# A change to a kernel

A Trainium2 kernel in raw Bass. Each change is traced through the code before it is run; then its result is given, and at the end why.

## The inputs

The reference program's inputs, by name, type and shape:

~~~text
x: float32 [3327, 256]
adj: int32 [3327, 3327]
L0_gnn_W: float32 [256, 256]
L0_gnn_r: float32 [512, 1]
L0_ffn_gate_w: float32 [256, 8]
L0_ffn_gate_b: float32 [8]
L0_ffn_W1: float32 [8, 256, 512]
L0_ffn_b1: float32 [8, 512]
L0_ffn_W2: float32 [8, 512, 256]
L0_ffn_b2: float32 [8, 256]
L1_gnn_weight: float32 [256, 256]
L1_gnn_weight_u: float32 [4, 64, 1]
L1_gnn_weight_v: float32 [4, 64, 1]
L1_gnn_bias: float32 [1, 256]
L1_gnn_proj_w: float32 [256, 256]
L1_gnn_proj_b: float32 [256]
L1_ffn_Wr: float32 [256, 8]
L1_ffn_br: float32 [8]
L1_ffn_ln_g: float32 [8, 256]
L1_ffn_ln_b: float32 [8, 256]
L1_ffn_W1: float32 [8, 256, 1024]
L1_ffn_b1: float32 [8, 1024]
L1_ffn_W2: float32 [8, 1024, 256]
L1_ffn_b2: float32 [8, 256]
~~~

## The kernel

This version passes the check below. Parts that the changes do not touch are left out, as marked.

~~~python
from contextlib import ExitStack
import concourse.bass as bass
from concourse import mybir
ALU = mybir.AluOpType
ACT = mybir.ActivationFunctionType
F32 = mybir.dt.float32
BF16 = mybir.dt.bfloat16
U8 = mybir.dt.uint8
I8 = mybir.dt.int8
U32 = mybir.dt.uint32
F8 = mybir.dt.float8e4
F8W = mybir.dt.float8e5
I32 = mybir.dt.int32
AXX = mybir.AxisListType.X
P = 128
NODES = 3327
T = 26
NP = T * P
D = 256
KC = D // P
VW = 260
E = 8
EPS = 1e-5
SLOPE = 0.2
PAIRS = T // 2
RUN_TILES = 2 * T + E - 1
SLOT_TILES = RUN_TILES
assert RUN_TILES % 4 == 3
MASK_AT = 0
MASK_WORDS = NP * T // 4
V_AT = MASK_AT + MASK_WORDS
WORK_AT = V_AT + T * VW
ARENA = 44184
# ... lines 34 to 39 stand in the diff
    def __init__(self, heads, bins, width):
        self.H = heads
        self.HD = D // heads
        self.B = bins
        self.W = width
        self.NQ = 3 if heads > 1 else 2
        self.blocks = NP // width
        self.tail = NP - self.blocks * width
# ... lines 48 to 50 left out
def program(nc, x_in, adjT, w0T, w0, r0, w1, w1T, uv1, proj_wT, bias1, proj_b1,
# ... lines 52 to 54 left out
    with ctx:
        def sb(name, shape, dt=F32):
            return ctx.enter_context(nc.sbuf_tensor(name, shape, dt))
        def sem(name):
            held.append(nc.alloc_semaphore(name=name))
            return held[-1]
        held = []
        def hand_over():
            got, ones_ = list(held), list(start_at_one)
            held.clear()
            start_at_one.clear()
            return got, ones_
        bank = [ctx.enter_context(nc.psum_tensor(f"bank{i}", [P, 512], F32)) for i in range(8)]
        X = sb("X", [P, T * D])
        arena = sb("arena", [P, ARENA])
        def words(start, n):
            return arena[:, start:start + n]
        mask = words(MASK_AT, MASK_WORDS).bitcast(U8)
        V = words(V_AT, T * VW)
        ident = sb("ident", [P, P])
        zeros = sb("zeros", [P, 512], BF16)
        bin_no = sb("bin_no", [P, 64])
        stats = sb("stats", [P, T * 6])
        mv = sb("mv", [P, T * 3])
        rstd = sb("rstd", [P, T])
        s_all = sb("s_all", [P, 2 * 4 * T])
        reach = sb("reach", [P, 8])
        reach_all = sb("reach_all", [P, 8])
        bin_w = sb("bin_w", [P, 4])
        s_min = sb("s_min", [P, 4])
        top_add = sb("top_add", [P, 4])
        edges = sb("edges", [P, 128])
        found = sb("found", [P, 4 * T])
        m_row = sb("m_row", [P, 4 * T])
        q_cols = sb("q_cols", [P, 3 * 4 * T])
        d_all = sb("d_all", [P, 4 * T])
# ... lines 91 to 94 left out
        earlier = sb("earlier", [P, P], BF16)
# ... lines 96 to 98 left out
        ones_t = sb("ones_t", [P, T])
# ... lines 100 to 104 left out
        den = sb("den", [P, 16])
        rden = sb("rden", [P, 16])
# ... lines 107 to 113 stand in the diff
                             x_in[g * PAIRS * P:(g + 1) * PAIRS * P, :].rearrange("(t p) d -> p t d", p=P)
                             ).then_inc(x_loaded, 16)
        spare_clean = sem("spare_clean")
        xe_clean = sem("xe_clean")
        id_zero = sem("id_zero")
        tri_base = sem("tri_base")
        def constants_gpsimd(pool):
            pool.memset(ident[:, :], 0.0).then_inc(id_zero, 1)
# ... lines 122 to 138 left out
            pool.memset(ones_t[:, :], 1.0).then_inc(const_ready, 1)
            pool.iota(row_id[:, :], [[P, T]], base=1, channel_multiplier=1,
                      allow_small_or_imprecise_dtypes=True).then_inc(const_ready, 1)
# ... lines 142 to 164 stand in the diff
                H, B = L.H, L.B
                k = WORK_AT
                self.w_cols = H * L.HD + 2 * H
                self.wmat = words(k, KC * self.w_cols)
                k += KC * self.w_cols
                self.wT = words(k, KC * D)
# ... lines 171 to 190 stand in the diff
                k += 8
                self.best = words(k, 1)
                k += 1
                self.qt = words(k, L.NQ * P)
# ... lines 195 to 205 stand in the diff
                    self.live = [words(k + s * H * L.W // 4, H * L.W // 4).bitcast(U8) for s in range(2)]
                    k += 2 * H * L.W // 4
# ... lines 208 to 213 stand in the diff
                    self.exp_bank = [bank[4 + h] for h in range(4)]
# ... lines 215 to 219 left out
                self.stat = sem(tag + "stat")
# ... lines 221 to 226 left out
                self.reach_part = sem(tag + "reach_part")
# ... lines 228 to 242 left out
                self.bin_steps = sem(tag + "bin_steps")
# ... lines 244 to 249 stand in the diff
                self.exps = sem(tag + "exps")
                self.qt_ready = sem(tag + "qt_ready")
                self.qt_copied = sem(tag + "qt_copied")
                self.q_stored = sem(tag + "q_stored")
# ... lines 254 to 256 left out
                self.rows_loaded = [sem(f"{tag}rows_loaded{s}") for s in range(2)]
                self.rows_free = [sem(f"{tag}rows_free{s}") for s in range(2)]
                self.prob_ready = [sem(f"{tag}prob_ready{s}") for s in range(self.slots)]
# ... lines 260 to 268 left out
                self.out_ready = sem(tag + "out_ready")
                self.x_added = sem(tag + "x_added")
# ... lines 271 to 307 left out
            def values_vector(self, v):
                L, H = self.L, self.L.H
# ... lines 310 to 324 left out
                def norm(i, s):
                    t = 2 * i + s
                    v.wait_ge(self.tp_ready[s], i + 1)
                    v.tensor_scalar(self.xn[s], X[:, at(t * D, D)], mv[:, at(t, 1)], rstd[:, at(t, 1)],
                                    ALU.subtract, ALU.mult).then_inc(self.xn_ready[s], 1)
                def keep(i, s):
# ... lines 331 to 333 left out
                    if H > 1:
                        v.tensor_copy(V[:, at(t * VW, VW)].rearrange("p (h n) -> p h n", n=65)[:, :, 0:64],
                                      vb[:, 0:D].rearrange("p (h n) -> p h n", n=64))
                        v.tensor_tensor(X[:, at(t * D, D)], X[:, at(t * D, D)], self.pbias[:, 0:D],
                                        ALU.add).then_inc(self.pb, 1)
                        v.wait_ge(self.pb, t + 2)
                        v.tensor_tensor(X[:, at(t * D, D)], bank[5 + s][:, 0:D], X[:, at(t * D, D)], ALU.add)
                    else:
                        v.tensor_copy(V[:, at(t * VW, D)], vb[:, 0:D])
                    v.tensor_copy(s_cols[:, at(t, 1), :], vb[:, D:D + 2 * H].rearrange("p (o q) -> p o q", o=1)
# ... lines 344 to 353 stand in the diff
                layer_norm_sqrt(a, self)
                with a.Fori(0, PAIRS) as i:
# ... lines 356 to 359 left out
            def values_tensor(self, pe):
                L, H = self.L, self.L.H
# ... lines 362 to 452 left out
            def own_row_tensor(self, pe):
                HT = self.L.H * T
# ... lines 455 to 457 left out
            def own_row_scalar(self, a):
                HT = self.L.H * T
                a.wait_ge(self.own_turned, 1)
                a.copy(self.own, bank[0][0:HT, 0:P]).then_inc(self.own_copied, 1)
            def own_row_sync(self, sp):
                HT = self.L.H * T
# ... lines 464 to 466 left out
            def reach_tensor(self, pe):
                H2 = 2 * self.L.H
                pe.wait_ge(self.reach_part, 2)
                pe.transpose(bank[7][0:H2, 0:P], reach[:, 0:H2], ident[:, :]).then_inc(self.reach_turned, 1)
# ... lines 471 to 474 left out
            def count_pairs(self, eng, body):
                with eng.Fori(0, PAIRS // 2) as g:
                    for half in range(2):
                        body(2 * g + half, g, half)
# ... lines 479 to 485 stand in the diff
                               ).then_inc(self.conv_a[s], 1)
# ... lines 487 to 493 stand in the diff
                                      mask[:, at((2 * pair + s) * NP + self.CA, NP - self.CA)]
                                      ).then_inc(self.conv_v[s], 1)
                self.count_pairs(v, body)
            def count_tensor(self, pe):
                H, B = self.L.H, self.L.B
                HB = H * B
                per = 512 // HB
                nb = -(-T // per)
                pe.wait_ge(self.edge_ready, H)
# ... lines 503 to 515 left out
            def rows_vector(self, v):
                L, H, B = self.L, self.L.H, self.L.B
                HB, HT = H * B, H * T
# ... lines 519 to 550 left out
            def rows_scalar(self, a):
                HT = self.L.H * T
                a.activation(d_all[:, 0:HT], s_all[:, 0:HT], ACT.Exp, scale=SLOPE)
                a.wait_ge(self.m_steps, 4)
                a.activation(q_cols[:, HT:2 * HT], q_cols[:, HT:2 * HT], ACT.Exp).then_inc(self.exps, 1)
            def rows_tensor(self, pe):
                HT = self.L.H * T
                pe.wait_ge(self.exps, 1)
                pe.wait_ge(self.cpos_done, 1)
                for q in range(2):
                    pe.transpose(bank[q][0:HT, 0:P], q_cols[:, q * HT:(q + 1) * HT], ident[:, :]
                                 ).then_inc(self.qt_ready, 1)
            def rows_sync(self, sp):
                HT = self.L.H * T
                sp.wait_ge(self.qt_copied, 2)
# ... lines 566 to 571 stand in the diff
                        body(2 * bp + r, bp, r, self.nt)
                body(self.L.blocks, self.L.blocks // 2, 0, self.L.tail // P)
            def attend_sync(self, sp):
                L = self.L
                q_all = qd[0:L.NQ * L.H * T, :].rearrange("(r t) p -> r (t p)", t=T)
                def body(b, bp, r, nt):
                    sp.wait_ge(self.rows_free[r], bp + 1)
                    w = nt * P
                    sp.dma_start(self.rows[r].rearrange("p (q w) -> p q w", w=L.W)[:, :, 0:w],
                                 q_all[:, at(b * L.W, w)].partition_broadcast(P)).then_inc(self.rows_loaded[r], 16)
                self.each_block(sp, body)
            def attend_scalar(self, a):
                L, H = self.L, self.L.H
                def body(b, bp, r, nt):
# ... lines 586 to 594 left out
            def attend_vector(self, v):
                L, H, W = self.L, self.L.H, self.L.W
# ... lines 597 to 643 left out
            def attend_tensor(self, pe):
                L, H, W = self.L, self.L.H, self.L.W
                cols = H * (L.HD + 1)
                def body(b, bp, r, nt):
# ... lines 648 to 650 left out
                    with pe.Fori(0, PAIRS) as i:
                        for s in range(2):
                            c = 2 * i + s
                            pe.wait_ge(self.prob_ready[s], b * PAIRS + i + 1)
                            for n in range(nt):
                                for h in range(H):
                                    hw = L.HD + 1
                                    last = pe.matmul(bank[n][:, h * hw:(h + 1) * hw],
                                                     self.prob[s][:, h * W + n * P:h * W + (n + 1) * P],
                                                     V[:, at(c * VW + h * hw, hw)],
# ... lines 661 to 698 stand in the diff
                    v.wait_ge(self.b_done, b + 1)
                    for n in range(nt):
# ... lines 701 to 760 stand in the diff
                    sp.dma_start(xd[at(i * 2 * P, 2 * P), :].rearrange("(t p) d -> p t d", p=P),
                                 X[:, at(i * 2 * D, 2 * D)].rearrange("p (t d) -> p t d", d=D)
                                 ).then_inc(self.x_kept, 16)
                sp.wait_ge(self.x_kept, 16 * PAIRS)
        class Signed:
            W = 512
            NT = W // P
            BLOCKS = NP // W
            STEP = 4
            STEPS = T // STEP
            HC = 65
            KW = 3 * HC
# ... lines 773 to 811 left out
            def each_block(self, eng, body):
                with eng.Fori(0, self.BLOCKS // 2) as j:
                    for r in range(2):
                        body(j, r, self.NT)
                body(self.BLOCKS // 2, 0, self.NT // 2)
# ... lines 817 to 820 left out
                    def body(j, r, nt):
                        sp.wait_ge(self.row_used[r], h * (4 - r) + j + 1)
                        sp.dma_start(self.row[r][:, 0:nt * P],
                                     flat[at(((2 * H + h) * T) * P + (2 * j + r) * self.W, nt * P)]
                                     .partition_broadcast(P)).then_inc(self.row_loaded[r], 16)
# ... lines 826 to 1047 left out
        class Experts:
# ... lines 1049 to 1145 left out
                self.stat = sem(tag + "stat")
# ... lines 1147 to 1153 left out
                self.exps = sem(tag + "exps")
# ... lines 1155 to 1182 left out
            def route_sync(self, sp, gate_w, gate_b, b1m, w2m, total, ln):
# ... lines 1184 to 1205 left out
                if self.second_norm:
                    sp.dma_start(self.b1, b1m).then_inc(self.b_loaded, 16)
# ... lines 1208 to 1214 stand in the diff
                    n[0] += 1
                    ins.then_inc(r, 1)
                    v.wait_ge(r, n[0])
                scale = rstd[:, :]
                if self.second_norm:
# ... lines 1220 to 1222 left out
                    v.tensor_scalar(self.scale_x, self.scale_x, EPS, None, ALU.add).then_inc(self.var_ready, 1)
                    v.wait_ge(self.sd_ready, 2)
                    step(v.reciprocal(self.scale_x, self.scale_x))
                    scale = self.scale_x
# ... lines 1227 to 1360 left out
            def route_tensor(self, pe):
# ... lines 1362 to 1369 left out
                def logits_of(i, s):
                    pe.wait_ge(self.xt_ready[s], i + 2)
                    for k in range(KC):
# ... lines 1373 to 1378 stand in the diff
                        turn(i + s, 1 - s)
# ... lines 1380 to 1520 left out
            def tiles_vector(self, v):
                v.wait_ge(self.b_loaded, 32)
                def tile(i, s):
# ... lines 1524 to 1528 left out
                    v.tensor_tensor(self.ysum[s], bank[5 + s][:, 0:D], self.b2[:, at(e * D, D)], ALU.add
                                    ).then_inc(self.ysum_ready, 1)
# ... lines 1531 to 1547 stand in the diff
        def layer_norm_stats(v, sems, nth=1, done=False):
            if not done:
                with v.Fori(0, 2) as half:
                    for q in range(PAIRS):
                        t = half * PAIRS + q
                        v.bn_stats(stats[:, at(t * 6, 6)], X[:, at(t * D, D)]).then_inc(sems.stat, 1)
            v.wait_ge(sems.stat, T * nth)
# ... lines 1555 to 1575 left out
        A0 = Attention(L0, "a0_")
        a0_sems, a0_ones = hand_over()
        def give_ones(eng, sems):
            for free in sems:
                eng.sem_inc(free, 1)
        with nc.Block() as block:
            @block.sync
            def _(sp):
                loads_sync(sp)
                give_ones(sp, a0_ones[0::2])
            @block.scalar
            def _(a):
                A0.values_sync(a)
            @block.tensor
            def _(pe):
                give_ones(pe, a0_ones[1::2])
# ... lines 1592 to 1650 stand in the diff
            with nc.Block() as block:
                @block.sync
                def _(sp):
                    X_.route_sync(sp, gate_w, gate_b, b1m, w2m, totals[0], ln)
                @block.gpsimd
                def _(pool):
                    X_.route_gpsimd(pool)
                @block.vector
                def _(v):
                    X_.route_vector(v)
                @block.scalar
                def _(a):
                    X_.route_scalar(a)
                @block.tensor
                def _(pe):
                    X_.route_tensor(pe)
            with nc.Block() as block:
                @block.sync
                def _(sp):
                    give_ones(sp, next_ones)
                    X_.tiles_sync(sp, w1m, b1m, b2m)
                @block.gpsimd
                def _(pool):
                    X_.tiles_gpsimd(pool, totals)
                @block.vector
                def _(v):
                    X_.tiles_vector(v)
                @block.scalar
                def _(a):
                    X_.tiles_scalar(a)
                @block.tensor
                def _(pe):
                    X_.tiles_tensor(pe)
# ... lines 1684 to 1693 left out
            def _(sp):
                A1.back_load(sp, 0)
                give_ones(sp, q1_ones)
                A1.own_row_sync(sp)
            @block.vector
            def _(v):
                A1.back_vector(v)
                A1.values_vector(v)
                A1.reach_vector(v)
                A1.far_vector(v)
            @block.scalar
            def _(a):
                A1.back_load(a, 1)
                A1.values_sync(a)
                A1.values_scalar(a)
                A1.own_row_scalar(a)
            @block.tensor
            def _(pe):
                A1.values_tensor(pe)
                A1.reach_tensor(pe)
                A1.own_row_tensor(pe)
# ... lines 1715 to 1720 left out
            def _(sp):
                with sp.If(sp.value_load(is_far[0:1, 0:1], min_val=0, max_val=1) > 0):
                    A1.rows_sync(sp)
                    A1.attend_sync(sp)
                with sp.Else():
                    Q1.row_sync(sp)
                give_ones(sp, x1_ones)
            @block.vector
            def _(v):
                with v.If(v.value_load(is_far[0:1, 0:1], min_val=0, max_val=1) > 0):
                    A1.bins_vector(v)
                    A1.count_vector(v)
                    A1.rows_vector(v)
                    A1.attend_vector(v)
                with v.Else():
                    Q1.split_vector(v)
            @block.scalar
            def _(a):
                with a.If(a.value_load(is_far[0:1, 0:1], min_val=0, max_val=1) > 0):
                    A1.count_scalar(a)
                    A1.rows_scalar(a)
                    A1.attend_scalar(a)
                with a.Else():
                    Q1.sign_scalar(a)
            @block.tensor
            def _(pe):
                with pe.If(pe.value_load(is_far[0:1, 0:1], min_val=0, max_val=1) > 0):
                    A1.count_tensor(pe)
                    A1.rows_tensor(pe)
                    pe.wait_ge(A1.qt_copied, 2)
                    A1.attend_tensor(pe)
                with pe.Else():
                    Q1.products_tensor(pe)
# ... lines 1754 to 1764 left out
    adjT = np.zeros((NP, NP), np.int32)
    adjT[:NODES, :NODES] = np.asarray(adj).T
    for n in range(NODES, NP):
        adjT[n, n] = 1
# ... lines 1769 to 1802 left out
    qd = nc.dram_tensor("qd", (3 * 4 * T, P), F32, kind="Internal").ap()
    xd = nc.dram_tensor("xd", (NP + P, D), F32, kind="Internal").ap()
    xe = nc.dram_tensor("xe", (NP + P, D), F32, kind="Internal").ap()
    xs = nc.dram_tensor("xs", (NP + P, D), F32, kind="Internal").ap()
# ... lines 1807 to 1809 left out
~~~

## The check

Each version is built for the chip and then run in the instruction-level simulator with its race detector on. The run must end, and the outputs must be finite and agree with the reference within bounds. A version can fail by a data race, a semaphore race, a deadlock, NaN or inf, wrong values, a read of memory that it has not written, or a refusal by the build. The simulator fills memory that was never written with NaN and refuses most reads of bytes that still belong to an earlier tile. The race detector takes semaphore waits and drains, with what follows from them, as order. Queue order serves between TensorE's matmuls and transposes, except in the row-tile case below; on another engine it does not order a compute instruction's write after an earlier compute instruction's read, whatever the distance. It also counts as data races, when nothing orders them, two engines on one PSUM bank and 32-partition quadrant, reads included; two matmuls from different row tiles of one tiling mode into one bank and quadrant; and two Pool instructions in which different Q7 cores both read or both write the same 16 partitions, the cores being counted from each operand's start partition. A wait on an engine's compute instruction covers its earlier compute instructions. Most reads of SBUF or PSUM bytes last written under another tensor's name are refused, padding included.

## Change 1, to the kernel above

~~~diff
--- before.py
+++ after.py
@@ -34,6 +34,10 @@
 QUICK_REACH = 60.0
 STEEP = 2.0 ** 100
 QUICK_SPAN = 75.0
+IDLE_PRODUCTS = 32
+IN_VALUES = 6
+SIDES = (0, 12, T)
+GROUPS = ((0, 12), (12, 21), (21, T))
 def at(start, size):
     return bass.ds(start, size)
 class Layer:
@@ -107,7 +111,7 @@
         start_at_one = []
         x_loaded = sem("x_loaded")
         const_ready = sem("const_ready")
-        mask_loaded = [sem("mask_loaded0"), sem("mask_loaded1")]
+        mask_loaded = [sem(f"mask_loaded{k}") for k in range(3)]
         def loads_sync(sp):
             for g in range(2):
                 sp.dma_start(X[:, g * PAIRS * D:(g + 1) * PAIRS * D].rearrange("p (t d) -> p t d", d=D),
@@ -142,23 +146,30 @@
             pool.iota(spare_row[:, :], [[1, 1]], base=NP + 1, channel_multiplier=1,
                       allow_small_or_imprecise_dtypes=True).then_inc(const_ready, 1)
         CONSTS = 10
+        mask_ready = sem("mask_ready")
         def mask_loads_gpsimd(pool, weights_loaded):
             pool.wait_ge(weights_loaded, 48)
             pool.wait_ge(x_loaded, 32)
-            def load(pair, slot):
-                for half in range(2):
-                    c = 2 * pair + half
-                    pool.dma_start(mask[:, at(c * NP, NP)].rearrange("p (a n) -> p a n", a=2),
-                                   adjT[at(c * P, P), :].rearrange("p (a n) -> p a n", a=2)
-                                   ).then_inc(mask_loaded[slot], 16)
-            load(0, 0)
-            load(1, 1)
-            with pool.Fori(0, PAIRS // 2 - 1) as g:
-                for slot in range(2):
-                    pool.wait_ge(mask_loaded[slot], 32 * g + 32)
-                    load(2 * g + 2 + slot, slot)
-            pool.wait_ge(mask_loaded[0], 32 * 6)
-            load(PAIRS - 1, 0)
+            m8 = mask.rearrange("p (c n) -> p c n", c=T)
+            def load(k):
+                side, c = k // PAIRS, 2 * (k % PAIRS)
+                a, b = SIDES[side] * P, SIDES[side + 1] * P
+                if k >= 3:
+                    pool.wait_ge(mask_loaded[k % 3], 16 * (k // 3))
+                pool.dma_start(m8[:, c:c + 2, a:b],
+                               adjT[c * P:(c + 2) * P, a:b].rearrange("(c p) n -> p c n", p=P)
+                               ).then_inc(mask_loaded[k % 3], 16)
+            for k in range(2 * PAIRS):
+                load(k)
+        def first_shift(v, k):
+            w = words(MASK_AT, MASK_WORDS).bitcast(U32).rearrange("p (c w) -> p c w", c=T)[
+                :, 2 * k:2 * k + 2, 0:SIDES[1] * P // 4]
+            v.wait_ge(mask_loaded[k % 3], 16 * (k // 3 + 1))
+            v.tensor_scalar(w, w, 3, None, ALU.logical_shift_left).then_inc(mask_ready, 1)
+        def second_shift(v, c):
+            w = words(MASK_AT, MASK_WORDS).bitcast(U32)[
+                :, at(c * (NP // 4) + SIDES[1] * P // 4, (T - SIDES[1]) * P // 4)]
+            v.tensor_scalar(w, w, 3, None, ALU.logical_shift_left).then_inc(mask_ready, 1)
         class Attention:
             def __init__(self, L, tag):
                 self.L, self.tag = L, tag
@@ -171,20 +182,23 @@
                 k += KC * D
                 self.attn_vec = words(k, KC * 2 * H)
                 k += KC * 2 * H
-                self.proj = words(k, KC * D)
-                k += KC * D
-                self.pbias = words(k, 2 * D)
-                k += 2 * D
+                if H > 1:
+                    self.proj = words(k, KC * D)
+                    k += KC * D
+                    self.pbias = words(k, 2 * D)
+                    k += 2 * D
                 self.xn = [words(k + s * D, D) for s in range(2)]
                 k += 2 * D
                 self.xt = [words(k + s * D, D) for s in range(2)]
                 k += 2 * D
-                self.conv = [words(k + s * NP // 2, NP // 2).bitcast(BF16) for s in range(2)]
-                k += NP
+                if H > 1:
+                    self.conv = [words(k + s * NP // 2, NP // 2).bitcast(BF16) for s in range(2)]
+                    k += NP
                 self.above = words(k, T * H * B // 2).bitcast(BF16)
                 k += T * H * B // 2
-                self.cpos = words(k, T * H * B)
-                k += T * H * B
+                n_cpos = T * H * B if H > 1 else 12 * B
+                self.cpos = words(k, n_cpos)
+                k += n_cpos
                 self.ones_row = words(k, P)
                 k += P
                 self.diag = words(k, 8)
@@ -195,11 +209,12 @@
                 self.own = words(k, P)[0:L.H * T, :]
                 k += L.NQ * P
                 assert k <= ARENA, (tag, k)
-                k = WORK_AT
+                if H > 1:
+                    k = WORK_AT
                 RW = L.NQ * H * L.W
                 self.rows = [words(k + r * RW, RW) for r in range(2)]
                 k += 2 * RW
-                self.slots = 2 if H > 1 else 4
+                self.slots = 2 if H > 1 else self.RING
                 self.prob = [words(k + s * H * L.W, H * L.W) for s in range(self.slots)]
                 k += self.slots * H * L.W
                 if H > 1:
@@ -208,6 +223,8 @@
                 else:
                     self.attn_out = words(k, T * D)
                     k += T * D
+                    self.exp_spare = words(k, 1)
+                    k += 1
                 assert k <= ARENA, (tag, k)
                 self.nt = L.W // P
                 if H > 1:
@@ -244,6 +261,7 @@
                 self.edge_ready = sem(tag + "edge_ready")
                 self.above_ready = sem(tag + "above_ready")
                 self.cpos_done = sem(tag + "cpos_done")
+                self.counted = sem(tag + "counted")
                 self.found_done = sem(tag + "found_done")
                 self.top_done = sem(tag + "top_done")
                 self.m_steps = sem(tag + "m_steps")
@@ -344,10 +362,16 @@
                                   ).then_inc(self.vp_free[s], 1)
                 for s in range(2):
                     norm(0, s)
-                with v.Fori(0, PAIRS - 1) as i:
+                alone = PAIRS - 1 if H > 1 else PAIRS - 1 - IN_VALUES
+                with v.Fori(0, alone) as i:
                     for s in range(2):
                         norm(i + 1, s)
                         keep(i, s)
+                for i in range(alone, PAIRS - 1):
+                    for s in range(2):
+                        norm(i + 1, s)
+                        keep(i, s)
+                    first_shift(v, i - alone)
                 for s in range(2):
                     keep(PAIRS - 1, s)
             def values_scalar(self, a):
@@ -479,7 +503,6 @@
                 body(PAIRS - 1, PAIRS // 2, 0)
             def count_scalar(self, a):
                 def body(pair, g, half):
-                    a.wait_ge(mask_loaded[half], 32 * (g + 1))
                     for s in range(2):
                         a.wait_ge(self.conv_used[s], pair + 1)
                         a.copy(self.conv[s][:, 0:self.CA], mask[:, at((2 * pair + s) * NP, self.CA)]
@@ -487,7 +510,6 @@
                 self.count_pairs(a, body)
             def count_vector(self, v):
                 def body(pair, g, half):
-                    v.wait_ge(mask_loaded[half], 32 * (g + 1))
                     for s in range(2):
                         v.wait_ge(self.conv_used[s], pair + 1)
                         v.tensor_copy(self.conv[s][:, self.CA:NP],
@@ -566,6 +588,110 @@
                 sp.dma_start(qd[0:2 * HT, :].rearrange("(q r) p -> r q p", r=HT),
                              self.qt[0:HT, 0:2 * P].rearrange("r (q p) -> r q p", p=P)).then_inc(self.q_stored, 16)
                 sp.wait_ge(self.q_stored, 16)
+            def group_columns(self, g):
+                t0, t1 = GROUPS[g]
+                if g == 0:
+                    return [bank[5 + (t - t0) // 8][:, at((t - t0) % 8 * 64, 64)] for t in range(t0, t1)]
+                return [bank[3 + (t - t0) // 3][:, at(D + 1 + (t - t0) % 3 * 64, 64)] for t in range(t0, t1)]
+            def group_count(self, pe, g, c):
+                t0 = GROUPS[g][0]
+                for n, col in enumerate(self.group_columns(g)):
+                    a = c * NP + (t0 + n) * P
+                    last = pe.matmul(col, mask.bitcast(F8)[:, a:a + P],
+                                     self.above[:, at(c * self.L.B, self.L.B)],
+                                     start=False, stop=False, skip_group_check=True)
+                return last
+            def first_count_tensor(self, pe):
+                pe.wait_ge(self.edge_ready, 1)
+                for b in (5, 6):
+                    pe.matmul(bank[b][:, :], zeros[:, 0:P], zeros[:, :], start=True, stop=True)
+                pe.wait_ge(self.above_ready, 1)
+                for c in range(T):
+                    if c % 2 == 0:
+                        pe.wait_ge(mask_ready, c // 2 + 1)
+                    last = self.group_count(pe, 0, c)
+                last.then_inc(self.counted, 1)
+                pe.wait_ge(self.exps, 1)
+                t0, t1 = GROUPS[0]
+                for q in range(2):
+                    pe.transpose(bank[7][0:t1 - t0, q * P:(q + 1) * P], q_cols[:, q * T + t0:q * T + t1], ident[:, :]
+                                 ).then_inc(self.qt_ready, 1)
+            def group_found(self, v, g):
+                t0, t1 = GROUPS[g]
+                n, B = t1 - t0, self.L.B
+                per = 8 if g == 0 else 3
+                first = 5 if g == 0 else 3
+                at_ = 0 if g == 0 else D + 1
+                for b in range(-(-n // per)):
+                    w = min(per, n - b * per) * B
+                    v.tensor_scalar(self.cpos[:, b * per * B:b * per * B + w], bank[first + b][:, at_:at_ + w], 0.0,
+                                    None, ALU.is_gt).then_inc(self.cpos_done, 1)
+            CPOS = (2, 5, 7)
+            def group_rows(self, v, g):
+                t0, t1 = GROUPS[g]
+                n, B = t1 - t0, self.L.B
+                v.wait_ge(self.cpos_done, self.CPOS[g])
+                f, m, si = found[:, t0:t1], m_row[:, t0:t1], s_all[:, T + t0:T + t1]
+                v.tensor_reduce(f, self.cpos[:, 0:n * B].rearrange("p (t b) -> p t b", b=B), AXX, ALU.add
+                                ).then_inc(self.found_done, 1)
+                v.wait_ge(self.found_done, g + 1)
+                v.tensor_scalar(m, f, bin_w[:, 0:1], top_add[:, 0:1], ALU.mult, ALU.add).then_inc(self.top_done, 1)
+                v.wait_ge(self.top_done, g + 1)
+                v.tensor_tensor(m, si, m, ALU.add).then_inc(self.m_steps, 1)
+                v.wait_ge(self.m_steps, 4 * g + 1)
+                v.scalar_tensor_tensor(out=f, in0=m, scalar=SLOPE, in1=m, op0=ALU.mult, op1=ALU.max
+                                       ).then_inc(self.m_steps, 1)
+                v.wait_ge(self.m_steps, 4 * g + 2)
+                v.tensor_tensor(q_cols[:, t0:t1], si, f, ALU.subtract).then_inc(self.m_steps, 1)
+                v.scalar_tensor_tensor(out=q_cols[:, T + t0:T + t1], in0=si, scalar=SLOPE, in1=f,
+                                       op0=ALU.mult, op1=ALU.subtract).then_inc(self.m_steps, 1)
+            def first_rows_vector(self, v):
+                for k in range(IN_VALUES, PAIRS):
+                    first_shift(v, k)
+                v.wait_ge(self.counted, 1)
+                self.group_found(v, 0)
+                self.group_rows(v, 0)
+                t0, t1 = GROUPS[0]
+                for q in range(2):
+                    v.wait_ge(self.qt_ready, q + 1)
+                    v.tensor_copy(self.qt[0:t1 - t0, q * P:(q + 1) * P], bank[7][0:t1 - t0, q * P:(q + 1) * P]
+                                  ).then_inc(self.qt_copied, 1)
+            def group_scalar(self, a, g):
+                t0, t1 = GROUPS[g]
+                a.wait_ge(self.m_steps, 4 * g + 4)
+                a.activation(q_cols[:, T + t0:T + t1], q_cols[:, T + t0:T + t1], ACT.Exp).then_inc(self.exps, 1)
+            def first_rows_scalar(self, a):
+                a.wait_ge(self.reach_part, 2)
+                a.activation(d_all[:, 0:T], s_all[:, 0:T], ACT.Exp, scale=SLOPE)
+                self.group_scalar(a, 0)
+            def group_sync(self, sp, g):
+                t0, t1 = GROUPS[g]
+                if g == 0:
+                    sp.wait_ge(self.qt_copied, 2)
+                    sp.dma_start(qd[0:2 * T, :].rearrange("(q r) p -> r q p", r=T)[t0:t1],
+                                 self.qt[0:t1 - t0, 0:2 * P].rearrange("r (q p) -> r q p", p=P)
+                                 ).then_inc(self.q_stored, 16)
+                    sp.wait_ge(self.q_stored, 16)
+                    return
+                sp.wait_ge(self.exps, g + 1)
+                for q in range(2):
+                    sp.dma_start(qd[q * T + t0:q * T + t1, :].rearrange("t p -> p t"),
+                                 q_cols[:, q * T + t0:q * T + t1], allow_slow_non_contiguous=True
+                                 ).then_inc(self.q_stored, 16)
+                sp.wait_ge(self.q_stored, 16 + 32 * g)
+            def single_sync(self, sp):
+                L = self.L
+                q_all = qd[0:2 * T, :].rearrange("(r t) p -> r (t p)", t=T)
+                self.group_sync(sp, 0)
+                for b in range(L.blocks + 1):
+                    r, w = b % 2, L.W if b < L.blocks else L.tail
+                    if b == 4:
+                        self.group_sync(sp, 1)
+                    if b == 7:
+                        self.group_sync(sp, 2)
+                    sp.wait_ge(self.rows_free[r], b // 2 + 1)
+                    sp.dma_start(self.rows[r].rearrange("p (q w) -> p q w", w=L.W)[:, :, 0:w],
+                                 q_all[:, b * L.W:b * L.W + w].partition_broadcast(P)).then_inc(self.rows_loaded[r], 16)
             def each_block(self, eng, body):
                 with eng.Fori(0, self.L.blocks // 2) as bp:
                     for r in range(2):
@@ -661,38 +787,72 @@
                                                      start=False, stop=False, skip_group_check=True)
                             last.then_inc(self.prob_used[s], 1)
                 self.each_block(pe, body)
+            RING = 8
             def each_chunk(self, eng, body):
-                with eng.Fori(0, T // 4) as i:
-                    for q in range(4):
-                        body(4 * i + q, q, i)
-                for q in range(T % 4):
-                    body(T // 4 * 4 + q, q, T // 4)
+                R = self.RING
+                with eng.Fori(0, T // R) as i:
+                    for q in range(R):
+                        body(R * i + q, q, i)
+                for q in range(T % R):
+                    body(T // R * R + q, q, T // R)
+            def ring_uses(self, q):
+                return T // self.RING + (q < T % self.RING)
+            def gelu_pairs(self, a, first, last):
+                for i in range(first, last):
+                    o = self.attn_out[:, i * 2 * D:(i + 1) * 2 * D]
+                    a.activation(o, o, ACT.Gelu).then_inc(self.out_ready, 1)
             def single_scalar(self, a):
-                def body(b, bp, r, nt):
-                    a.wait_ge(self.rows_loaded[r], 16 * (bp + 1))
+                def block_of(b, nt):
+                    r = b % 2
+                    a.wait_ge(self.rows_loaded[r], 16 * (b // 2 + 1))
                     def chunk(c, q, i):
-                        s, used = q % 2, b * PAIRS + 2 * i + q // 2
+                        s, used = q % 2, b * PAIRS + self.RING // 2 * i + q // 2
                         a.wait_ge(self.exp_used[s], used + 1)
                         a.activation(self.exp_bank[s][:, 0:nt * P], self.rows[r][:, 0:nt * P], ACT.Exp,
                                      bias=s_all[:, at(c, 1)]).then_inc(self.exp_ready[s], 1)
                     self.each_chunk(a, chunk)
-                self.each_block(a, body)
-            def single_vector(self, v):
-                L, W, nt_ = self.L, self.L.W, self.nt
-                def larger(b, r, nt, c, q, i):
-                    w, s, used = nt * P, q % 2, b * PAIRS + 2 * i + q // 2
-                    v.wait_ge(self.prob_used[q], b * (7 - q // 2) + i + 1)
+                def exp_again():
+                    a.activation(self.exp_spare, ones_t[:, 0:1], ACT.Exp)
+                for b in range(3):
+                    block_of(b, self.nt)
+                self.group_scalar(a, 1)
+                block_of(3, self.nt)
+                a.wait_ge(self.banks_free[0], 3)
+                self.gelu_pairs(a, 0, 4)
+                exp_again()
+                block_of(4, self.nt)
+                self.group_scalar(a, 2)
+                for b in range(5, 7):
+                    block_of(b, self.nt)
+                a.wait_ge(self.banks_free[1], 4)
+                self.gelu_pairs(a, 4, 9)
+                exp_again()
+                block_of(7, self.nt)
+                block_of(8, self.L.tail // P)
+                a.wait_ge(self.banks_free[1], 5)
+                self.gelu_pairs(a, 9, 12)
+                a.wait_ge(self.banks_free[0], 6)
+                self.gelu_pairs(a, 12, PAIRS)
+            def single_vector(self, v, stat):
+                L, W, nt_, R = self.L, self.L.W, self.nt, self.RING
+                assert L.blocks == 8 and T == 3 * R + 2
+                def larger(b, nt, c, q, i):
+                    w, r, s, used = nt * P, b % 2, q % 2, b * PAIRS + R // 2 * i + q // 2
+                    v.wait_ge(self.prob_used[q], b * self.ring_uses(q) + i + 1)
                     v.wait_ge(self.exp_ready[s], used + 1)
                     v.scalar_tensor_tensor(out=self.prob[q][:, 0:w], in0=self.rows[r][:, W:W + w],
                                            scalar=d_all[:, at(c, 1)], in1=self.exp_bank[s][:, 0:w],
                                            op0=ALU.mult, op1=ALU.max).then_inc(self.exp_used[s], 1)
                 def masked(b, nt, c, q, i):
-                    w, s, used = nt * P, q % 2, b * PAIRS + 2 * i + q // 2
+                    w, s, used = nt * P, q % 2, b * PAIRS + R // 2 * i + q // 2
                     v.wait_ge(self.exp_used[s], used + 2)
                     v.tensor_tensor(self.prob[q][:, 0:w], self.prob[q][:, 0:w], mask[:, at(c * NP + b * W, w)],
                                     ALU.min).then_inc(self.prob_ready[q], 1)
-                def normalise(b, bp, r, nt):
-                    v.wait_ge(self.acc_done[r], bp + 1)
+                def normalise(b, nt):
+                    r = b % 2
+                    v.wait_ge(self.acc_done[r], b // 2 + 1)
+                    if b in (1, 3):
+                        self.group_found(v, b // 2 + 1)
                     for n in range(nt):
                         last = v.reciprocal(rden[:, n:n + 1], bank[3 * r + n][:, D:D + 1])
                     last.then_inc(self.b_done, 1)
@@ -701,60 +861,92 @@
                         last = v.tensor_scalar(self.attn_out[:, at((b * nt_ + n) * D, D)], bank[3 * r + n][:, 0:D],
                                                rden[:, n:n + 1], None, ALU.mult)
                     last.then_inc(self.banks_free[r], 1)
-                def body(b, bp, r, nt, earlier_block=None):
-                    larger(b, r, nt, 0, 0, 0)
-                    for q in range(4):
-                        larger(b, r, nt, q + 1, (q + 1) % 4, (q + 1) // 4)
+                def add_pairs(first, last):
+                    for i in range(first, last):
+                        v.wait_ge(self.out_ready, i + 1)
+                        xs_ = X[:, i * 2 * D:(i + 1) * 2 * D]
+                        v.tensor_tensor(xs_, xs_, self.attn_out[:, i * 2 * D:(i + 1) * 2 * D], ALU.add
+                                        ).then_inc(self.x_added, 1)
+                def stats_of(first, last):
+                    for i in range(first, last):
+                        v.wait_ge(self.x_added, i + 1)
+                        for t in (2 * i, 2 * i + 1):
+                            v.bn_stats(stats[:, t * 6:t * 6 + 6], X[:, t * D:(t + 1) * D]).then_inc(stat, 1)
+                def block_of(b, nt):
+                    if b == 1:
+                        for k in range(3):
+                            v.wait_ge(mask_loaded[k], 16 * ((2 * PAIRS - 1 - k) // 3 + 1))
+                    larger(b, nt, 0, 0, 0)
+                    for q in range(R):
+                        larger(b, nt, q + 1, (q + 1) % R, (q + 1) // R)
                         masked(b, nt, q, q, 0)
-                    if earlier_block is not None:
-                        normalise(*earlier_block)
-                    with v.Fori(1, T // 4) as i:
-                        for q in range(4):
-                            larger(b, r, nt, 4 * i + q + 1, (q + 1) % 4, i + (q + 1) // 4)
-                            masked(b, nt, 4 * i + q, q, i)
-                    n = T // 4
-                    larger(b, r, nt, T - 1, 1, n)
+                        if b == 1:
+                            second_shift(v, q)
+                        if q == 3 and b > 0:
+                            normalise(b - 1, nt_)
+                    if b in (2, 4):
+                        self.group_rows(v, b // 2)
+                    if b == 5:
+                        add_pairs(0, 4)
+                    if b == 6:
+                        stats_of(0, 4)
+                    if b == 7:
+                        add_pairs(4, 7)
+                    if b == 8:
+                        stats_of(4, 7)
+                    n = T // R
+                    with v.Fori(1, n) as i:
+                        for q in range(R):
+                            larger(b, nt, R * i + q + 1, (q + 1) % R, i + (q + 1) // R)
+                            masked(b, nt, R * i + q, q, i)
+                            if b == 1:
+                                second_shift(v, R * i + q)
+                    larger(b, nt, T - 1, 1, n)
                     for q in range(2):
-                        masked(b, nt, 4 * n + q, q, n)
-                    v.wait_ge(self.prob_ready[1], (b + 1) * 7)
-                    v.sem_inc(self.rows_free[r], 1)
-                B = L.blocks
-                body(0, 0, 0, nt_)
-                with v.Fori(0, (B - 2) // 2) as j:
-                    body(2 * j + 1, j, 1, nt_, (2 * j, j, 0, nt_))
-                    body(2 * j + 2, j + 1, 0, nt_, (2 * j + 1, j, 1, nt_))
-                body(B - 1, B // 2 - 1, 1, nt_, (B - 2, B // 2 - 1, 0, nt_))
-                body(B, B // 2, 0, L.tail // P, (B - 1, B // 2 - 1, 1, nt_))
-                normalise(B, B // 2, 0, L.tail // P)
+                        masked(b, nt, R * n + q, q, n)
+                        if b == 1:
+                            second_shift(v, R * n + q)
+                    v.wait_ge(self.prob_ready[1], (b + 1) * self.ring_uses(1))
+                    v.sem_inc(self.rows_free[b % 2], 1)
+                for b in range(L.blocks):
+                    block_of(b, nt_)
+                block_of(L.blocks, L.tail // P)
+                add_pairs(7, 9)
+                stats_of(7, 9)
+                add_pairs(9, 12)
+                stats_of(9, 12)
+                normalise(L.blocks, L.tail // P)
+                add_pairs(12, PAIRS)
+                stats_of(12, PAIRS)
             def single_tensor(self, pe):
                 L = self.L
-                def body(b, bp, r, nt):
-                    pe.wait_ge(self.banks_free[r], bp + 1)
+                def block_of(b, nt):
+                    r = b % 2
+                    group = {1: 1, 3: 2}.get(b)
+                    pe.wait_ge(self.banks_free[r], b // 2 + 1)
+                    w = D + 1 if group is None else D + 1 + 3 * L.B
                     for n in range(nt):
-                        pe.matmul(bank[3 * r + n][:, 0:D + 1], zeros[:, 0:P], zeros[:, 0:D + 1], start=True,
-                                  stop=True)
+                        pe.matmul(bank[3 * r + n][:, 0:w], zeros[:, 0:P], zeros[:, 0:w], start=True, stop=True)
                     def chunk(c, q, i):
-                        pe.wait_ge(self.prob_ready[q], b * (7 - q // 2) + i + 1)
+                        pe.wait_ge(self.prob_ready[q], b * self.ring_uses(q) + i + 1)
                         for n in range(nt):
                             last = pe.matmul(bank[3 * r + n][:, 0:D + 1], self.prob[q][:, n * P:(n + 1) * P],
                                              V[:, at(c * VW, D + 1)], start=False, stop=False,
                                              skip_group_check=True)
                         last.then_inc(self.prob_used[q], 1)
-                    self.each_chunk(pe, chunk)
+                        if group is not None:
+                            pe.wait_ge(mask_ready, PAIRS + c + 1)
+                            self.group_count(pe, group, c)
+                    if group is None:
+                        self.each_chunk(pe, chunk)
+                    else:
+                        for c in range(T):
+                            chunk(c, c % self.RING, c // self.RING)
                     pe.matmul(bank[3 * r][:, 0:64], zeros[:, 0:P], zeros[:, 0:64], start=False, stop=False,
                               skip_group_check=True).then_inc(self.acc_done[r], 1)
-                self.each_block(pe, body)
-            def gelu_scalar(self, a):
-                a.wait_ge(self.banks_free[0], self.L.blocks // 2 + 1 + 1)
-                for i in range(PAIRS):
-                    o = self.attn_out[:, i * 2 * D:(i + 1) * 2 * D]
-                    a.activation(o, o, ACT.Gelu).then_inc(self.out_ready, 1)
-            def gelu_vector(self, v):
-                with v.Fori(0, PAIRS) as i:
-                    v.wait_ge(self.out_ready, i + 1)
-                    xs = X[:, at(i * 2 * D, 2 * D)]
-                    v.tensor_tensor(xs, xs, self.attn_out[:, at(i * 2 * D, 2 * D)], ALU.add
-                                    ).then_inc(self.x_added, 1)
+                for b in range(L.blocks):
+                    block_of(b, self.nt)
+                block_of(L.blocks, L.tail // P)
             def gelu_sync(self, sp):
                 with sp.Fori(0, PAIRS) as i:
                     sp.wait_ge(self.x_added, i + 1)
@@ -1208,7 +1400,7 @@
                     sp.wait_ge(self.x_spilled, 16)
                     sp.wait_ge(self.lng_loaded, 32)
             def route_vector(self, v):
-                layer_norm_stats(v, self)
+                layer_norm_stats(v, self, done=not self.second_norm)
                 r = self.route
                 n = [0]
                 def step(ins):
@@ -1373,6 +1565,11 @@
                         last = pe.matmul(bank[2][:, at((2 * i + s) * E, E)], self.xt[s][:, k * P:(k + 1) * P],
                                          self.gate[:, k * E:(k + 1) * E], start=(k == 0), stop=(k == KC - 1))
                     last.then_inc(self.lg_done, 1)
+                    idle_product()
+                def idle_product():
+                    pe.matmul(bank[6][:, :], zeros[:, 0:P], zeros[:, :], start=True, stop=True)
+                with pe.Fori(0, IDLE_PRODUCTS):
+                    idle_product()
                 turn(0, 0)
                 with pe.Fori(0, PAIRS - 1) as i:
                     for s in range(2):
@@ -1531,17 +1728,9 @@
                     v.wait_ge(self.ysum_ready, g + 1)
                     v.tensor_scalar(self.ry[s], self.ysum[s], slot_w[:, at(g, 1)], None, ALU.mult
                                     ).then_inc(self.ry_ready[s], 1)
-                slices = 26
-                size = MASK_WORDS // slices
                 for s in range(2):
                     tile(0, s)
-                with v.Fori(1, slices + 1) as i:
-                    if not self.second_norm:
-                        m32 = words(MASK_AT, MASK_WORDS).bitcast(U32)[:, at((i - 1) * size, size)]
-                        v.tensor_scalar(m32, m32, 3, None, ALU.logical_shift_left)
-                    for s in range(2):
-                        tile(i, s)
-                with v.Fori(slices + 1, RUN_TILES // 2) as i:
+                with v.Fori(1, RUN_TILES // 2) as i:
                     for s in range(2):
                         tile(i, s)
                 tile(RUN_TILES // 2, 0)
@@ -1592,59 +1781,42 @@
             @block.gpsimd
             def _(pool):
                 constants_gpsimd(pool)
+        X0 = Experts(512, "x0_", V_AT, 38016, False)
+        x0_sems, x0_ones = hand_over()
         with nc.Block() as block:
             @block.sync
             def _(sp):
-                A0.rows_sync(sp)
+                give_ones(sp, x0_ones)
+                for t in (xs, xd, out):
+                    sp.dma_start(t[NP:NP + P, :], zeros[:, :].bitcast(F32)).then_inc(spare_clean, 16)
+                A0.single_sync(sp)
+                A0.gelu_sync(sp)
+                sp.wait_ge(spare_clean, 48)
             @block.gpsimd
             def _(pool):
                 mask_loads_gpsimd(pool, A0.w_loaded)
+                pool.dma_start(xe.rearrange("(t p) d -> p t d", p=P),
+                               zeros[:, :].bitcast(F32).rearrange("p (o d) -> p o d", o=1).to_broadcast([P, T + 1, D])
+                               ).then_inc(xe_clean, 16)
+                pool.wait_ge(xe_clean, 16)
             @block.vector
             def _(v):
                 v.wait_ge(x_loaded, 32)
                 A0.values_vector(v)
                 A0.reach_vector(v)
                 A0.bins_vector(v)
-                A0.count_vector(v)
-                A0.rows_vector(v)
+                A0.first_rows_vector(v)
+                A0.single_vector(v, X0.stat)
             @block.scalar
             def _(a):
                 A0.values_scalar(a)
-                A0.count_scalar(a)
-                A0.rows_scalar(a)
+                A0.first_rows_scalar(a)
+                A0.single_scalar(a)
             @block.tensor
             def _(pe):
                 A0.values_tensor(pe)
                 A0.reach_tensor(pe)
-                A0.count_tensor(pe)
-                A0.rows_tensor(pe)
-        X0 = Experts(512, "x0_", V_AT, 38016, False)
-        x0_sems, x0_ones = hand_over()
-        with nc.Block() as block:
-            @block.sync
-            def _(sp):
-                A0.attend_sync(sp)
-                give_ones(sp, x0_ones)
-                for t in (xs, xd, out):
-                    sp.dma_start(t[NP:NP + P, :], zeros[:, :].bitcast(F32)).then_inc(spare_clean, 16)
-                A0.gelu_sync(sp)
-                sp.wait_ge(spare_clean, 48)
-            @block.gpsimd
-            def _(pool):
-                pool.dma_start(xe.rearrange("(t p) d -> p t d", p=P),
-                               zeros[:, :].bitcast(F32).rearrange("p (o d) -> p o d", o=1).to_broadcast([P, T + 1, D])
-                               ).then_inc(xe_clean, 16)
-                pool.wait_ge(xe_clean, 16)
-            @block.vector
-            def _(v):
-                A0.single_vector(v)
-                A0.gelu_vector(v)
-            @block.scalar
-            def _(a):
-                A0.single_scalar(a)
-                A0.gelu_scalar(a)
-            @block.tensor
-            def _(pe):
+                A0.first_count_tensor(pe)
                 A0.single_tensor(pe)
         nc.clear_and_free_semaphores(a0_sems)
         def experts_blocks(X_, totals, next_ones, gate_w, gate_b, w1m, b1m, w2m, b2m, ln=None):
~~~

### Trace

1. Hunks in order.
- Constants: `SIDES`, `GROUPS`, `IN_VALUES`, `IDLE_PRODUCTS`.
- `mask_loaded` goes from two semaphores to three, and `mask_ready` is new. Mask loading is split into 26 DMAs over two column sides. `first_shift` and `second_shift` shift the mask in place.
- Attention arena: for H == 1 `proj`, `pbias` and `conv` go, `cpos` shrinks, `rows` no longer restarts at `WORK_AT`, there are 8 `prob` slots and `exp_spare` is added. `counted` is a new semaphore.
- `values_vector`: the last six trips are unrolled with `first_shift`.
- `count_scalar` and `count_vector` lose their mask waits.
- New group methods use banks 3 to 7, `cpos`, `found`, `m_row`, `q_cols`, `qt`, `qd`.
- `single_*` is rewritten: ring of 8, Gelu, residual add and statistics interleaved.
- `route_vector` skips its statistics for X0. `route_tensor` adds idle products into bank 6. `tiles_vector` loses its mask shift.
- The two A0 blocks merge into one.

2. Mask loads. Load k uses semaphore k % 3, and for k >= 3 waits `16 * (k // 3)`. Load 3 waits for 16 on semaphore 0, load 25 for 128 on semaphore 1. One DMA is in flight per semaphore, so no wait is met by a mixture of increments. Final totals are 9, 9 and 8 loads. At b == 1 the formula `(25 - k) // 3 + 1` gives 9, 9, 8. These agree.

3. Shifts. `first_shift` runs for k = 0..5 in values and 6..12 in `first_rows_vector`, so `mask_ready` reaches 13. It covers words 0..383 of each 832-word chunk. `second_shift` covers words 384..831, once for each c = 0..25 in block 1 (q = 0..7, then 8..23, then 24, 25). PE waits `PAIRS + c + 1`, which is exactly the shift of its own c. Bytes 0/1 become 0/8 with no carry across bytes. Blocks 0 to 3 read columns below 1536, already shifted. Side-1 DMA bytes are disjoint from `first_shift`.

4. Space for H = 1. MASK_WORDS is 21632 and WORK_AT is 28392, which leaves 15792 words (63168 bytes). The assert 8 blocks with tail fits W = 384. The column slices fix B = 64. Visible regions: wmat 516, wT 512, attn_vec 4, xn 512, xt 512, above 832, cpos 768, ones_row 128, small fields 17, qt 256: 4057. Then rows 1536, prob 3072, attn_out 6656, exp_spare 1: 11265. The total is 15322 words, 61288 bytes, with 1880 bytes to spare. Fields in left-out lines cannot be added.

5. PSUM for the groups. Group 0 has 12 tiles: bank 5 holds 8 and bank 6 holds 4, both zeroed with `start=True`. Group 1 has 9 tiles, three each in banks 3, 4, 5 at columns 257..448. Group 2 has 5 tiles in banks 3 and 4. The zeroing width in blocks 1 and 3 is 257 + 192 = 449, under 512. Following the Trainium skill on PSUM, that opening matmul clears and then sets the bits, so later products accumulate. `cpos_done` grows by 2, 3, 2, matching `CPOS = (2, 5, 7)`. `group_found(1)` overwrites `cpos` after `found_done >= 1` was waited, so the earlier reduce has finished.

6. Does block 1 zero bank 5 while VectorE still reads group 0 there? PE first passes block 0's `prob_ready` waits, raised by VectorE after `group_found(v, 0)`. That is ordered.

7. The two transposes of group 0. The removed path wrote `bank[q][0:HT, 0:P]`, a bank for each q. The new path writes
`pe.transpose(bank[7][0:t1 - t0, q * P:(q + 1) * P], ...).then_inc(self.qt_ready, 1)`,
so q = 0 lands in bank 7 columns 0..127 and q = 1 in bank 7 columns 128..255. Both take partitions 0..11, in quadrant 0. VectorE does
`v.wait_ge(self.qt_ready, q + 1)` then `v.tensor_copy(self.qt[...], bank[7][...])`.
At q = 0 it waits only for `qt_ready >= 1`. PE issues the q = 1 transpose with no wait after the first; its only gate, `exps >= 1`, comes before both. Could another edge order the second transpose before the copy? VectorE's next wait, for 2, comes after that copy is issued. Could one order the copy before the transpose? PE waits on nothing VectorE raises after `qt_ready`. So the q = 0 read of bank 7 quadrant 0 and the q = 1 write of the same bank and quadrant are unordered. The Trainium skill on PSUM counts disjoint columns of one bank and quadrant as a collision, so separate columns do not help. This is a PSUM conflict between TensorE and VectorE on the first pass.

8. Is the step reached? `m_steps` goes to 4 in `group_rows(v, 0)`, then `group_scalar(a, 0)` raises `exps` to 1. PE's `counted` follows 13 `mask_ready` values, all raised before VectorE waits on `counted`. No cycle shows. The number of `above_ready` increments is in left-out lines.

9. Later groups. `group_rows` 1 runs in block 2 (`m_steps` 8) and ScalarE takes it after block 2. `exps` 2 releases `group_sync(1)` before rows 4, which start at tile 12. Group 2 (tiles 21..25) raises `exps` to 3 after ScalarE's block 4, before rows 7. `q_stored` totals are 16, 48, 80, matching `16 + 32 * g`. These close.

10. Gelu. `banks_free[0] >= 3` means normalise(2): tiles 0..8 are ready and pairs 0..3 need tiles 0..7. `banks_free[1] >= 4` means normalise(5): tiles 0..17, pairs 4..8. A value of 5 means normalise(7): tiles up to 23, pairs 9..11. `banks_free[0] >= 6` is normalise(8). `add_pairs` at b = 5 and b = 7 needs only Gelus that ScalarE issues before those blocks' exponentials, so nothing hangs. `X0.stat` gets 26 increments, matching T.

11. Idle products write bank 6 in routing. Any other users there would be in left-out lines, so nothing is concluded.

12. Weighing: ring counts, group boundaries, mask order and Gelu order hold on the printed lines. Step 7 holds on every schedule, since the missing order is structural, and it falls before the attention loop. The forecast is that the race detector reports bank 7, TensorE's second transpose against VectorE's first copy.

Verdict before the run: it fails with a data race (chance of passing: 5 in 100).

### Result

The version failed with a data race.

~~~text
PsumBankConflict: PSUM bank conflict (core 0): DVE READ(bank7) and the earlier PE WRITE(bank7) both use PSUM bank 7, partitions 0-31, and nothing orders them: the earlier instruction is PE instruction #426 and engine DVE is only synchronized with PE instructions through #425.
Prior Instruction I-3989 :  PE Matmult out=[dt.float32@bank7_set+128:[[512, 12], [1, 128]]] in=[dt.float32@ident_set:[[128, 128], [1, 128]], dt.float32@q_cols_set+26:[[312, 128], [1, 12]]] start_tensor_calc=True stop_tensor_calc=True is_transpose=True tile_size=(128, 32) tile_position=(0, 0)  update:S[a0_qt_ready]++1
Current Instruction I-689 : DVE TensorCopy wait:S[a0_qt_ready]>=1 out=[dt.float32@arena_set+32185:[[44184, 12], [1, 128]]] in=[dt.float32@bank7_set:[[512, 12], [1, 128]]]  update:S[a0_qt_copied]++1
~~~

## Trying a fix

Step 7 found this fault. PE #426, output `bank7_set+128`, is the q = 1 transpose; I-689, waiting for `a0_qt_ready` >= 1, is the q = 0 copy, ordered only through #425. Both copies must wait for 2, which keeps bank 7.

~~~diff
--- before.py
+++ after.py
@@ -654,5 +654,5 @@
                 t0, t1 = GROUPS[0]
                 for q in range(2):
-                    v.wait_ge(self.qt_ready, q + 1)
+                    v.wait_ge(self.qt_ready, 2)
                     v.tensor_copy(self.qt[0:t1 - t0, q * P:(q + 1) * P], bank[7][0:t1 - t0, q * P:(q + 1) * P]
                                   ).then_inc(self.qt_copied, 1)
~~~

Both transposes raise `qt_ready` without waiting for VectorE's copies, so the count reaches 2 and no cycle arises. Each copy of bank 7 then follows both writes. Space and semaphore totals stay the same. The later Exp writes wait through `qt_copied`, the stores and `rows_loaded`. The remaining risk is a hidden second fault, chiefly the idle products in bank 6 or a left-out count. Chance of passing: 77 in 100.

The patched version passed the check.

The run confirms that waiting for both transposes before either copy removes the reported conflict, and that nothing behind it fails this check; the patched version was not run on a chip. It cures the fault. It gives up no permitted overlap: both touch quadrant 0 of bank 7, so the first copy and the second transpose may not run at the same time. Another place to mend, in place of this patch, is PE: with the waits for `q + 1` kept, a wait for `qt_copied` >= 1 before its second transpose would also order the pair. Together with the patch that wait would deadlock, since the first copy would then wait for the second transpose.

## Why change 1 failed

The deciding rule is in the Trainium skill on PSUM and in the failing run's message: two engines on one bank and 32-partition quadrant conflict, reads included, unless ordered. In the passing kernel `rows_tensor` wrote `bank[q]`, so each transpose had its own bank.

A chip would be exposed too. The PSUM page measures `PSUM_COLLISION`, status 1004, and wrong data for a reader overlapping a TensorE write even at disjoint columns. Whether these two overlap in time there was not run.

The trace in hindsight. The forecast was right, and step 7 decided it. Two statements are false.

Step 4: "small fields 17" is 8 words too many. `diag` and `best` take 9, so the first part is 4049 words and the total 15314, or 61256 bytes, with 1912 to spare. The message bears out the part before `qt`: 32185 - 28392 = 3793 words. The remark about fields in left-out lines is also void, since the size lines of this layout are all printed.

Step 7: "PE waits on nothing VectorE raises after `qt_ready`" is too wide. `single_tensor` later waits on `prob_ready` and `banks_free`; true is that no such wait stands before the second transpose.

Step 10 rests on `banks_free` starting at 1, which is left out. Steps 8 and 11 left `above_ready` and bank 6 open; the failing run does not settle bank 6, but the patched version passed with both.

To carry over. When transposes that had a PSUM bank each are packed into column ranges of one bank, check the order of each reader against every write into that bank and quadrant, not only against the one whose columns it reads. Either the reader waits for the other write, or that write waits for the reader.
